# A change to a kernel

A Trainium2 kernel in Tile for eight cores. Each change is traced through the code before it is run; then its result is given, and at the end why.

## The inputs

From the reference program:

~~~python
kernel_name = 'mk_adaln_d1_jaxref_r8_065c93'
~~~

The reference program's inputs, by name, type and shape, before any split over the cores:

~~~text
L0_attn_hidden_states: bfloat16 [4, 1024, 128]
L0_attn_q_a: bfloat16 [16, 128, 64]
L0_attn_q_b: bfloat16 [16, 64, 8]
L0_attn_k_a: bfloat16 [16, 128, 64]
L0_attn_k_b: bfloat16 [16, 64, 8]
L0_attn_v_w: bfloat16 [128, 128]
L0_attn_v_b: bfloat16 [128]
L0_attn_o_w: bfloat16 [128, 128]
L0_attn_o_b: bfloat16 [128]
L0_ffn_gate_w: bfloat16 [128, 8]
L0_ffn_bias: bfloat16 [8]
L0_ffn_up_w: bfloat16 [8, 128, 512]
L0_ffn_up_b: bfloat16 [8, 512]
L0_ffn_down_w: bfloat16 [8, 512, 128]
L0_ffn_down_b: bfloat16 [8, 128]
L0_ffn_sw_up: bfloat16 [128, 512]
L0_ffn_sb_up: bfloat16 [512]
L0_ffn_sw_down: bfloat16 [512, 128]
L0_ffn_sb_down: bfloat16 [128]
L0_c: bfloat16 [4, 128]
L0_wmod: bfloat16 [128, 768]
~~~

## The kernel

This version passes the check below.

~~~python
import numpy as np
import concourse.bass as bass
import concourse.tile as tile
from concourse import mybir
BF = mybir.dt.bfloat16
F32 = mybir.dt.float32
I32 = mybir.dt.int32
AF = mybir.ActivationFunctionType
OP = mybir.AluOpType
AX = mybir.AxisListType
ET = mybir.EngineType
P = 128
H = 16
NE = 8
SCALE = float(1.0 / np.sqrt(8.0))
def input_shard_spec():
    return {
        "L0_attn_hidden_states": (("core_a", "core_b"), None, None),
        "L0_c": (("core_a", "core_b"), None),
    }
def bank_kinds(hf):
    kinds = []
    if hf == 1:
        for s in range(4):
            for jp in range(2):
                kinds.append([(s, 2 * jp, 2, 0, 256, 0, False)])
    b = 4 * hf
    for jp in range(2):
        kinds.append([(b, 2 * jp, 2, 0, 256, 0, True)])
    for jp in range(2):
        kinds.append([(b + 1, 2 * jp, 2, 64, 192, 0, True), (b + 3, 2 * jp, 2, 192, 64, 384, True)])
    kinds.append([(b + 2, 0, 4, 128, 128, 0, True)])
    return kinds
def kernel(tc, ins, outs):
    nc = tc.nc
    I = {k[3:]: v for k, v in ins.items()}
    out = outs[0]
    pid = nc.partition_id()
    par = nc.snap(pid % 2, min_val=0, max_val=1)
    mask_np = np.zeros((2, P, 64), np.float32)
    for c in range(2):
        for j in range(64):
            mask_np[c, : 4 * (j // 2) + 2 * c + j % 2 + 1, j] = 1.0
    mask_d = nc.inline_tensor(mask_np, name="maskc")
    with (
        tc.tile_pool(name="const", bufs=1) as cp,
        tc.tile_pool(name="work", bufs=2) as wp,
        tc.tile_pool(name="pt", bufs=4) as ptp,
        tc.tile_pool(name="small", bufs=4) as sp,
        tc.tile_pool(name="ps3", bufs=1, space=bass.MemoryType.PSUM) as ps3,
        tc.tile_pool(name="ps2", bufs=1, space=bass.MemoryType.PSUM) as ps2,
        tc.tile_pool(name="psY", bufs=2, space=bass.MemoryType.PSUM) as psY,
        tc.tile_pool(name="psM", bufs=1, space=bass.MemoryType.PSUM) as psM,
    ):
        def t3():
            return ps3.tile([P, 3, 512], F32, name="S3", tag="S3")
        def t2():
            return ps2.tile([P, 2, 512], F32, name="S2", tag="S2")
        def tY():
            return psY.tile([P, 512], F32, name="Y", tag="Y")
        def tM(shape=(P, 512), dt=F32):
            return psM.tile(list(shape), dt, name="M", tag="M")
        x_sb = cp.tile([P, 2, 4, P], BF, name="x_sb")
        xv = I["attn_hidden_states"][0].rearrange("(f p i) d -> f p i d", f=2, i=4)
        nc.sync.dma_start(out=x_sb[:, 0], in_=xv[0])
        c_col = cp.tile([P, 1], BF, name="c_col")
        nc.scalar.dma_start(out=c_col[:], in_=I["c"].rearrange("o k -> k o"))
        wmod = cp.tile([P, 768], BF, name="wmod")
        nc.scalar.dma_start(out=wmod[:], in_=I["wmod"][:, :])
        qa = cp.tile([P, H, 64], BF, name="qa")
        ka = cp.tile([P, H, 64], BF, name="ka")
        nc.sync.dma_start(out=ka[:], in_=I["attn_k_a"].rearrange("h d r -> d h r"))
        qb = cp.tile([P, 8, 16], BF, name="qb")
        kb = cp.tile([P, 8, 16], BF, name="kb")
        nc.vector.memset(kb[:], 0.0)
        nc.vector.memset(qb[:], 0.0)
        for (t_, nm) in ((kb, "attn_k_b"), (qb, "attn_q_b")):
            v_ = I[nm].rearrange("(p two) r e -> two r p e", two=2)
            for h2 in range(2):
                nc.gpsimd.dma_start(out=t_[64 * h2:64 * h2 + 64, :, 8 * h2:8 * h2 + 8], in_=v_[h2])
        nc.sync.dma_start(out=qa[:], in_=I["attn_q_a"].rearrange("h d r -> d h r"))
        ident = cp.tile([P, P], BF, name="ident")
        nc.gpsimd.memset(ident[:], 0.0)
        nc.gpsimd.affine_select(out=ident[:], in_=ident[:], compare_op=OP.not_equal, fill=1.0, base=0, pattern=[[-1, P]], channel_multiplier=1)
        vaug = [cp.tile([P, 4, H, 32], BF, name=f"vaug{f}") for f in range(2)]
        nc.gpsimd.memset(vaug[0][:], 1.0)
        vw = cp.tile([P, P], BF, name="vw")
        nc.sync.dma_start(out=vw[:], in_=I["attn_v_w"][:, :])
        mask = cp.tile([P, 64], BF, name="mask")
        nc.gpsimd.dma_start(out=mask[:], in_=mask_d[bass.ds(par, 1)].rearrange("o p j -> p (o j)"))
        nc.gpsimd.memset(vaug[1][:], 1.0)
        nc.sync.dma_start(out=x_sb[:, 1], in_=xv[1])
        ow = cp.tile([P, P], BF, name="ow")
        nc.sync.dma_start(out=ow[:], in_=I["attn_o_w"][:, :])
        vb_col = cp.tile([P, 1], BF, name="vb_col")
        nc.sync.dma_start(out=vb_col[:], in_=I["attn_v_b"].rearrange("(k o) -> k o", o=1))
        ob_col = cp.tile([P, 1], BF, name="ob_col")
        nc.sync.dma_start(out=ob_col[:], in_=I["attn_o_b"].rearrange("(k o) -> k o", o=1))
        gate_w = cp.tile([P, NE], BF, name="gate_w")
        nc.sync.dma_start(out=gate_w[:], in_=I["ffn_gate_w"][:, :])
        gbias_row = cp.tile([1, NE], BF, name="gbias_row")
        nc.sync.dma_start(out=gbias_row[:], in_=I["ffn_bias"].rearrange("(o e) -> o e", o=1))
        upw = cp.tile([P, NE + 1, 512], BF, name="upw")
        dnw = cp.tile([P, NE + 1, 4, P], BF, name="dnw")
        nc.sync.dma_start(out=upw[:, NE], in_=I["ffn_sw_up"][:, :])
        nc.sync.dma_start(out=dnw[:, NE], in_=I["ffn_sw_down"].rearrange("(p c) d -> p c d", c=4))
        upb = cp.tile([P, NE + 1, 4], BF, name="upb")
        nc.sync.dma_start(out=upb[:, 0:NE], in_=I["ffn_up_b"].rearrange("e (p c) -> p e c", c=4))
        nc.sync.dma_start(out=upb[:, NE], in_=I["ffn_sb_up"].rearrange("(p c) -> p c", c=4))
        dnb = cp.tile([1, NE + 1, 2, P], BF, name="dnb")
        for i in range(2):
            nc.sync.dma_start(out=dnb[:, 0:NE, i], in_=I["ffn_down_b"].rearrange("(o e) d -> o e d", o=1))
            nc.sync.dma_start(out=dnb[:, NE, i], in_=I["ffn_sb_down"].rearrange("(o d) -> o d", o=1))
        for e in range(0, NE, 2):
            nc.sync.dma_start(out=upw[:, e:e + 2], in_=I["ffn_up_w"][e:e + 2].rearrange("e d i -> d e i"))
            nc.sync.dma_start(out=dnw[:, e:e + 2], in_=I["ffn_down_w"][e:e + 2].rearrange("e (p c) d -> p e c d", c=4))
        ones = cp.tile([P, P], BF, name="ones")
        nc.vector.memset(ones[:], 1.0)
        silu = sp.tile([P, 1], F32, name="silu")
        nc.scalar.activation(silu[:], c_col[:], AF.Tanh, scale=0.5)
        nc.vector.tensor_scalar(silu[:], silu[:], 0.5, 0.5, OP.mult, OP.add)
        nc.vector.tensor_tensor(silu[:], silu[:], c_col[:], OP.mult)
        silu3 = cp.tile([P, 3], BF, name="silu3")
        for k in range(3):
            nc.vector.tensor_copy(silu3[:, k:k + 1], silu[:])
            if k < 2:
                nc.vector.tensor_tensor(silu[:], silu[:], silu3[:, k:k + 1], OP.subtract)
        mod_ps = tY()
        for k in range(6):
            nc.tensor.matmul(mod_ps[:, 3 * k:3 * k + 3], wmod[:, 128 * k:128 * k + 128], silu3[:], start=True, stop=True)
        mod = cp.tile([P, 6], F32, name="mod")
        nc.vector.tensor_reduce(mod[:], mod_ps[:, 0:18].rearrange("p (k t) -> p k t", t=3), AX.X, OP.add)
        cap1 = cp.tile([P, 2], F32, name="cap1")
        nc.vector.tensor_scalar_add(cap1[:], mod[:, 1:5:3], 1.0)
        def rsqrt(v, n):
            y = sp.tile([P, n], F32, name="rsq")
            t = sp.tile([P, n], F32, name="rsqt")
            nc.vector.tensor_scalar(y[:].bitcast(I32), v.bitcast(I32), 1, -1, OP.logical_shift_right, OP.bitwise_xor)
            nc.vector.tensor_scalar_add_int(y[:].bitcast(I32), y[:].bitcast(I32), 0x5F3759DF + 1)
            for _ in range(3):
                nc.vector.scalar_tensor_tensor(t[:], y[:], -0.5, y[:], OP.mult, OP.mult)
                nc.vector.tensor_tensor(t[:], t[:], v, OP.mult)
                nc.vector.scalar_tensor_tensor(y[:], t[:], 1.5, y[:], OP.add, OP.mult)
            return y
        def layernorm(src, n, dst):
            mv = sp.tile([P, n, 2], F32, name="mv")
            for s in range(n):
                st = sp.tile([P, 6], F32, name="st")
                nc.vector.bn_stats(st[:], src[:, s])
                nc.vector.bn_aggr(mv[:, s], st[:])
            ve = sp.tile([P, n], F32, name="ve")
            nc.vector.tensor_scalar_add(ve[:], mv[:, :, 1], 1e-5)
            r = rsqrt(ve[:], n)
            for s in range(n):
                nc.vector.tensor_scalar(dst[:, s], src[:, s], mv[:, s, 0:1], r[:, s:s + 1], OP.subtract, OP.mult)
        Wk = cp.tile([P, P], BF, name="Wk")
        Wq = cp.tile([P, 4, P], BF, name="Wq")
        nc.vector.memset(Wq[:], 0.0)
        def combine(a_, b_, pt, which):
            tp = pt.bitcast(BF) if False else pt
            for pr in range(8):
                nc.tensor.transpose(tp[:, pr], a_[:, 2 * pr:2 * pr + 2].rearrange("d h r -> d (h r)"), ident[:])
            aT = wp.tile([P, 8, P], BF, name="aT")
            nc.vector.tensor_copy(aT[:], tp[:])
            w_ps = tY()
            for pr in range(8):
                nc.tensor.matmul(w_ps[:, 16 * pr:16 * pr + 16], aT[:, pr], b_[:, pr], start=True, stop=True)
            if which == "k":
                nc.vector.tensor_copy(Wk[:], w_ps[:, 0:P])
            else:
                for j in range(4):
                    nc.vector.tensor_copy(
                        Wq[:, j].rearrange("d (i jj e) -> d i jj e", i=4, jj=4)[:, :, j],
                        w_ps[:, 0:P].rearrange("d (i jj e) -> d i jj e", i=4, jj=4)[:, :, j],
                    )
        hT = cp.tile([P, 1024], BF, name="hT")
        kT = [cp.tile([P, 512], BF, name=f"kT{f}") for f in range(2)]
        qT = [cp.tile([P, 4, 256], BF, name=f"qT{f}") for f in range(2)]
        vwT = cp.tile([P, P], BF, name="vwT")
        def prep(f):
            xh = cp.tile([P, 4, P], BF, name=f"xh{f}")
            layernorm(x_sb[:, f], 4, xh)
            yield
            tp = tM((P, 4, P), BF)
            for s in range(4):
                nc.tensor.transpose(tp[:, s], xh[:, s], ident[:])
            nc.vector.tensor_scalar(
                hT[:, 512 * f:512 * f + 512].rearrange("d (p i) -> d i p", i=4),
                tp[:], cap1[:, 0:1], mod[:, 0:1], OP.mult, OP.add)
            yield
            ps = tM()
            nc.tensor.matmul(ps[:], Wk[:], hT[:, 512 * f:512 * f + 512], start=True, stop=True)
            nc.vector.tensor_copy(kT[f][:], ps[:])
            yield
            own = hT[:, 512 * f:512 * f + 512].rearrange("d (p c i) -> d c p i", c=2, i=2)
            for jp in range(2):
                ps = tM()
                for jj in range(2):
                    nc.tensor.matmul(ps[:, 256 * jj:256 * jj + 256], Wq[:, 2 * jp + jj], own[:, bass.ds(par, 1)].rearrange("d c p i -> d (c p) i"), start=True, stop=True)
                nc.vector.tensor_copy(qT[f][:, 2 * jp:2 * jp + 2].rearrange("p j q -> p (j q)"), ps[:])
                yield
            ps = tM()
            for s in range(4):
                nc.tensor.matmul(ps[:, 128 * s:128 * s + 128], hT[:, 512 * f + 128 * s:512 * f + 128 * s + 128], vwT[:], start=True, stop=True)
            nc.vector.tensor_copy(vaug[f][:, :, :, 0:8], ps[:].rearrange("p (s h e) -> p s h e", s=4, h=H))
            yield
        p0 = prep(0)
        next(p0)
        combine(ka, kb, ps3.tile([P, 8, P], BF, name="tpk", tag="S3"), "k")
        combine(qa, qb, ps2.tile([P, 8, P], BF, name="tpq", tag="S2"), "q")
        tv = tY()
        tvb = psY.tile([P, P], BF, name="tvb", tag="Y")
        nc.tensor.transpose(tvb[:], vw[:], ident[:])
        nc.vector.tensor_copy(vwT[:], tvb[:])
        for _ in p0:
            pass
        gg = cp.tile([P, 2], F32, name="gg")
        owgT = cp.tile([P, P], BF, name="owgT")
        brow = cp.tile([1, 2, P], BF, name="brow")
        gb_bc = cp.tile([P, P], F32, name="gb_bc")
        def late_consts():
            sgn = sp.tile([P, 2], F32, name="sgn")
            m2 = mod[:, 2:6:3]
            nc.vector.scalar_tensor_tensor(gg[:], m2, -1.0, m2, OP.mult, OP.max)
            nc.vector.tensor_scalar(sgn[:], m2, 0.0, 2.0, OP.is_ge, OP.mult)
            nc.vector.tensor_scalar_add(sgn[:], sgn[:], -1.0)
            nc.vector.scalar_tensor_tensor(gg[:], gg[:], 0.25, sgn[:], OP.max, OP.mult)
            owg = cp.tile([P, P], BF, name="owg")
            nc.vector.tensor_scalar(owg[:], ow[:], gg[:, 0:1], None, OP.mult)
            obg = cp.tile([P, 1], BF, name="obg")
            nc.vector.tensor_tensor(obg[:], ob_col[:], gg[:, 0:1], OP.mult)
            dgb = cp.tile([P, P], BF, name="dgb")
            nc.vector.tensor_scalar(dgb[:], ident[:], gg[:, 1:2], None, OP.mult)
            tp = tM((P, P), BF)
            nc.tensor.transpose(tp[:], owg[:], ident[:])
            nc.vector.tensor_copy(owgT[:], tp[:])
            yield
            ps = tM()
            nc.tensor.matmul(ps[0:1, 0:P], vb_col[:], owgT[:], start=True, stop=False)
            nc.tensor.matmul(ps[0:1, 0:P], obg[:], ident[:], start=False, stop=True)
            nc.vector.tensor_copy(brow[:, 0], ps[0:1, 0:P])
            nc.vector.tensor_copy(brow[:, 1], ps[0:1, 0:P])
            yield
            ps = tM()
            nc.tensor.matmul(ps[:, 0:P], ones[:], dgb[:], start=True, stop=True)
            nc.vector.tensor_copy(gb_bc[:], ps[:, 0:P])
            yield
        Zall = cp.tile([P, 2, 2, H], F32, name="Zall")
        x1 = [cp.tile([P, 2, P], F32, name=f"x1{f}") for f in range(2)]
        h2T = [cp.tile([P, 2, P], BF, name=f"h2T{f}") for f in range(2)]
        wgt = [cp.tile([P, 2, NE], F32, name=f"wgt{f}") for f in range(2)]
        Ytiles = {}
        def chain(f):
            yT = wp.tile([P, 4, 256], BF, name="yT")
            for jp in range(2):
                nc.vector.tensor_copy(yT[:, 2 * jp:2 * jp + 2].rearrange("p j q -> p (j q)"), Ytiles[f][jp][:])
            yield
            yn = tM((P, 2, 4, P), BF)
            for i2 in range(2):
                for j in range(4):
                    nc.tensor.transpose(yn[:, i2, j], yT[:, j, i2:256:2], ident[:])
            ynr = yn[:].rearrange("p t j (i e) -> p t j i e", e=32)
            Z = Zall[:, f].rearrange("p t (i j) -> p t j i", j=4)
            rz = sp.tile([P, 2, 4, 4], F32, name="rz")
            ynat = wp.tile([P, 2, H, 8], BF, name="ynat")
            for t in range(2):
                nc.vector.tensor_copy(Z[:, t], ynr[:, t, :, :, 8])
                nc.vector.reciprocal(rz[:, t], Z[:, t])
                nc.vector.tensor_tensor(
                    ynat[:, t].rearrange("p (i j) e -> p j i e", j=4), ynr[:, t, :, :, 0:8],
                    rz[:, t].unsqueeze(3).to_broadcast([P, 4, 4, 8]), OP.mult)
            yield
            tp = tM((P, 2, P), BF)
            for t in range(2):
                nc.tensor.transpose(tp[:, t], ynat[:, t].rearrange("p h e -> p (h e)"), ident[:])
            ynT = wp.tile([P, 2, P], BF, name="ynT")
            nc.vector.tensor_copy(ynT[:], tp[:])
            yield
            o_ps = tM()
            nc.tensor.matmul(o_ps[:, 0:256], ones[0:1, :], brow[:].rearrange("o i d -> o (i d)"), start=True, stop=False, skip_group_check=True)
            for t in range(2):
                nc.tensor.matmul(o_ps[:, 128 * t:128 * t + 128], ynT[:, t], owgT[:], start=False, stop=(t == 1), skip_group_check=True)
            nc.vector.tensor_tensor(
                x1[f][:], o_ps[:, 0:256].rearrange("p (i d) -> p i d", i=2),
                x_sb[:, f].rearrange("p (c i) d -> p c i d", c=2)[:, bass.ds(par, 1)].rearrange("p c i d -> p (c i) d"), OP.add)
            xh2 = wp.tile([P, 2, P], BF, name="xh2")
            layernorm(x1[f], 2, xh2)
            yield
            tp = tM((P, 2, P), BF)
            for t in range(2):
                nc.tensor.transpose(tp[:, t], xh2[:, t], ident[:])
            nc.vector.tensor_scalar(h2T[f][:], tp[:], cap1[:, 1:2], mod[:, 3:4], OP.mult, OP.add)
            yield
            g_ps = tM()
            for t in range(2):
                nc.tensor.matmul(g_ps[:, 8 * t:8 * t + 8], h2T[f][:, t], gate_w[:], start=True, stop=False)
                nc.tensor.matmul(g_ps[:, 8 * t:8 * t + 8], ones[0:1, :], gbias_row[:], start=False, stop=True)
            sc = sp.tile([P, 2, NE], F32, name="sc")
            nc.scalar.activation(sc[:], g_ps[:, 0:16].rearrange("p (i e) -> p i e", i=2), AF.Tanh, scale=0.5)
            nc.vector.tensor_scalar(sc[:], sc[:], 0.5, 0.5, OP.mult, OP.add)
            m8 = sp.tile([P, 2, 8], F32, name="m8")
            for t in range(2):
                nc.vector.max(m8[:, t], sc[:, t])
            den = sp.tile([P, 2], F32, name="den")
            nc.vector.scalar_tensor_tensor(den[:], m8[:, :, 0], 1e-6, m8[:, :, 1], OP.add, OP.add)
            nc.vector.reciprocal(den[:], den[:])
            for t in range(2):
                nc.vector.scalar_tensor_tensor(wgt[f][:, t], sc[:, t], m8[:, t, 1:2], sc[:, t], OP.is_ge, OP.mult)
            nc.vector.tensor_tensor(wgt[f][:], wgt[f][:], den[:].unsqueeze(2).to_broadcast([P, 2, NE]), OP.mult)
            yield
        banks = [(f, kind, i) for f in range(2) for kind in bank_kinds(f) for i in range(4)]
        groups = []
        pos = 0
        while pos < len(banks):
            n = 3 if len(groups) % 2 == 0 else 2
            groups.append(banks[pos:pos + n])
            pos += n
        pts = {}
        def qk(g):
            grp = groups[g]
            S = t3() if g % 2 == 0 else t2()
            for pc in range(2):
                for b, (f, kind, i) in enumerate(grp):
                    if pc < len(kind):
                        s, j0, nj, q0, n, off, _ = kind[pc]
                        nc.tensor.matmul(
                            S[:, b, off:off + nj * n],
                            kT[s // 4][32 * i:32 * i + 32, 128 * (s % 4):128 * (s % 4) + 128],
                            qT[f][32 * i:32 * i + 32, j0:j0 + nj, q0:q0 + n],
                            start=True, stop=True)
            nb = len(grp)
            PT = ptp.tile([P, 3, 512], BF, name="PT")
            nc.scalar.activation(PT[:, 0:nb], S[:, 0:nb], AF.Exp, scale=SCALE)
            b = 0
            while b < nb:
                geo = [p[2:] for p in grp[b][1]]
                e = b + 1
                while e < nb and [p[2:] for p in grp[e][1]] == geo:
                    e += 1
                for (s, j0, nj, q0, n, off, diag) in grp[b][1]:
                    if diag:
                        v = PT[:, b:e, off:off + nj * n].rearrange("p b (j n) -> p b j n", n=n)[:, :, :, 0:64]
                        nc.vector.tensor_tensor(v, v, mask[:].unsqueeze(1).unsqueeze(1).to_broadcast([P, e - b, nj, 64]), OP.mult)
                b = e
            pts[g] = PT
        def pv(g):
            grp = groups[g]
            PT = pts.pop(g)
            for pc in range(2):
                for jj in range(4):
                    for b, (f, kind, i) in enumerate(grp):
                        if pc < len(kind) and jj < kind[pc][2]:
                            s, j0, nj, q0, n, off, _ = kind[pc]
                            j = j0 + jj
                            if f not in Ytiles:
                                Ytiles[f] = [tY(), tY()]
                            nc.tensor.matmul(
                                Ytiles[f][j // 2][32 * i:32 * i + 32, 256 * (j % 2) + q0:256 * (j % 2) + q0 + n],
                                vaug[s // 4][:, s % 4, 4 * i + j],
                                PT[:, b, off + jj * n:off + jj * n + n],
                                start=(s == 0 and j % 2 == 0), stop=False,
                                skip_group_check=True)
        def step(gens):
            while gens:
                try:
                    next(gens[0])
                    return
                except StopIteration:
                    gens.pop(0)
        n_a = 4 * len(bank_kinds(0))
        lastA = max(g for g, grp in enumerate(groups) if any(b[0] == 0 for b in grp))
        firstB = min(g for g, grp in enumerate(groups) if any(b[0] == 1 for b in grp))
        fill = [prep(1), late_consts()]
        acc = [cp.tile([P, 2, P], F32, name=f"acc{f}") for f in range(2)]
        mine = [cp.tile([P, 2, P], BF, name=f"mine{f}") for f in range(2)]
        every = [cp.tile([P, 8, 256], BF, name=f"every{f}") for f in range(2)]
        def expert(f, e, k):
            h2f = h2T[f][:].rearrange("d i t -> d (i t)")
            U = (t3() if k % 2 == 0 else t2())
            hact = wp.tile([P, 4, 256], BF, name="hact")
            for c in range(4):
                u = U[:, c // 2, 256 * (c % 2):256 * (c % 2) + 256]
                nc.tensor.matmul(u, upw[:, e, c:512:4], h2f, start=True, stop=True)
                nc.scalar.activation(hact[:, c], u, AF.Gelu, bias=upb[:, e, c:c + 1])
            return hact
        def expert_down(f, e, hact):
            d_ps = tY()
            nc.tensor.matmul(d_ps[:, 0:256], ones[0:1, :], dnb[:, e].rearrange("o i d -> o (i d)"), start=True, stop=False, skip_group_check=True)
            for c in range(4):
                for t in range(2):
                    nc.tensor.matmul(d_ps[:, 128 * t:128 * t + 128], hact[:, c, 128 * t:128 * t + 128], dnw[:, e, c], start=False, stop=(c == 3 and t == 1), skip_group_check=True)
            if e == NE:
                nc.vector.tensor_copy(acc[f][:], d_ps[:, 0:256].rearrange("p (i d) -> p i d", i=2))
            else:
                for t in range(2):
                    nc.vector.scalar_tensor_tensor(acc[f][:, t], d_ps[:, 128 * t:128 * t + 128], wgt[f][:, t, e:e + 1], acc[f][:, t], OP.mult, OP.add)
        def finish_half(f):
            mx = sp.tile([P, 2], F32, name="mx")
            nc.vector.tensor_reduce(mx[:], acc[f][:], AX.X, OP.max, apply_absolute_value=True)
            nc.vector.tensor_scalar_add(mx[:], mx[:], 1e-5)
            nc.vector.reciprocal(mx[:], mx[:])
            for t in range(2):
                nc.vector.scalar_tensor_tensor(acc[f][:, t], acc[f][:, t], mx[:, t:t + 1], gb_bc[:], OP.mult, OP.mult)
            nc.vector.tensor_tensor(mine[f][:], acc[f][:], x1[f][:], OP.add)
            with tc.collective(replica_groups=[list(range(8))], shared_outs=[every[f][:]], sems=1) as cc:
                (recv,) = cc.sems
                cc.remote_dma_broadcast_einops(every[f][:], mine[f][:].rearrange("p i d -> p (i d)"), remote_sem=recv, repeat="R p f -> S p R f")
                cc.wait_inc(recv, 16, acquire=[every[f][:]])
            nc.sync.dma_start(
                out=out.rearrange("b (f p c i) d -> f p b (c i d)", f=2, c=2, i=2)[f],
                in_=every[f][:].rearrange("p (b c) x -> p b (c x)", c=2))
        with tc.manual_schedule(engines={ET.PE}):
            qk(0)
            qk(1)
            for g in range(len(groups)):
                if g + 2 == firstB:
                    while fill:
                        step(fill)
                if g + 2 < len(groups):
                    qk(g + 2)
                pv(g)
                if g == lastA:
                    fill.append(chain(0))
                    step(fill)
                elif g > 0:
                    step(fill)
            while fill:
                step(fill)
            fill = [chain(1)]
            step(fill)
            order = [NE] + list(range(NE))
            pend = None
            for f in range(2):
                for k, e in enumerate(order):
                    ha = expert(f, e, k)
                    if pend is not None:
                        expert_down(*pend)
                        if pend[0] == 0 and f == 1:
                            finish_half(0)
                    pend = (f, e, ha)
                    step(fill)
                while fill:
                    step(fill)
            expert_down(*pend)
        finish_half(1)
~~~

## The check

Each version is built for the chip and then run in the instruction-level simulator with its race detector on. The run must end, and the outputs must be finite and agree with the reference within bounds. A version can fail by a data race, a semaphore race, a deadlock, NaN or inf, wrong values, a read of memory that it has not written, or a refusal by the build. The simulator fills memory that was never written with NaN and refuses most reads of bytes that still belong to an earlier tile. Tile gives a tile its slot at its first write; tiles of one tag take their slots in the order in which the code first writes them, while other ready work may be reordered; a deadlock over slots is found when the kernel is built. The race detector takes semaphore waits and drains, with what follows from them, as order. Queue order serves between TensorE's matmuls and transposes, except in the row-tile case below; on another engine it does not order a compute instruction's write after an earlier compute instruction's read, whatever the distance. It also counts as data races, when nothing orders them, two engines on one PSUM bank and 32-partition quadrant, reads included; two matmuls from different row tiles of one tiling mode into one bank and quadrant; and two Pool instructions in which different Q7 cores both read or both write the same 16 partitions, the cores being counted from each operand's start partition. A wait on an engine's compute instruction covers its earlier compute instructions. Most reads of SBUF or PSUM bytes last written under another tensor's name are refused, padding included.

## Change 1, to the kernel above

~~~diff
--- before.py
+++ after.py
@@ -47,48 +47,44 @@
         tc.tile_pool(name="work", bufs=2) as wp,
         tc.tile_pool(name="pt", bufs=4) as ptp,
         tc.tile_pool(name="small", bufs=4) as sp,
-        tc.tile_pool(name="ps3", bufs=1, space=bass.MemoryType.PSUM) as ps3,
-        tc.tile_pool(name="ps2", bufs=1, space=bass.MemoryType.PSUM) as ps2,
-        tc.tile_pool(name="psY", bufs=2, space=bass.MemoryType.PSUM) as psY,
-        tc.tile_pool(name="psM", bufs=1, space=bass.MemoryType.PSUM) as psM,
+        tc.tile_pool(name="ps", bufs=1, space=bass.MemoryType.PSUM) as ps,
     ):
+        def bank(b, shape=(P, 512), dt=F32, nb=1):
+            return ps.tile(list(shape), dt, name=f"b{b}", offset=2048 * b, bufs=1, tag=f"b{b}_{nb}")
         def t3():
-            return ps3.tile([P, 3, 512], F32, name="S3", tag="S3")
+            return bank(0, (P, 3, 512), nb=3)
         def t2():
-            return ps2.tile([P, 2, 512], F32, name="S2", tag="S2")
-        def tY():
-            return psY.tile([P, 512], F32, name="Y", tag="Y")
+            return bank(3, (P, 2, 512), nb=2)
         def tM(shape=(P, 512), dt=F32):
-            return psM.tile(list(shape), dt, name="M", tag="M")
+            return bank(7, shape, dt)
+        ms = tc.manual_schedule(engines={ET.PE, ET.DVE, ET.Activation})
+        ms.__enter__()
+        ident = cp.tile([P, P], BF, name="ident")
+        nc.gpsimd.memset(ident[:], 0.0)
+        nc.gpsimd.affine_select(out=ident[:], in_=ident[:], compare_op=OP.not_equal, fill=1.0, base=0, pattern=[[-1, P]], channel_multiplier=1)
         x_sb = cp.tile([P, 2, 4, P], BF, name="x_sb")
         xv = I["attn_hidden_states"][0].rearrange("(f p i) d -> f p i d", f=2, i=4)
         nc.sync.dma_start(out=x_sb[:, 0], in_=xv[0])
         c_col = cp.tile([P, 1], BF, name="c_col")
         nc.scalar.dma_start(out=c_col[:], in_=I["c"].rearrange("o k -> k o"))
+        ka = cp.tile([P, 8, P], BF, name="ka")
+        nc.sync.dma_start(out=ka[:], in_=I["attn_k_a"].rearrange("h (a i t) r -> (h a) i (t r)", i=8, t=2))
         wmod = cp.tile([P, 768], BF, name="wmod")
         nc.scalar.dma_start(out=wmod[:], in_=I["wmod"][:, :])
-        qa = cp.tile([P, H, 64], BF, name="qa")
-        ka = cp.tile([P, H, 64], BF, name="ka")
-        nc.sync.dma_start(out=ka[:], in_=I["attn_k_a"].rearrange("h d r -> d h r"))
-        qb = cp.tile([P, 8, 16], BF, name="qb")
-        kb = cp.tile([P, 8, 16], BF, name="kb")
-        nc.vector.memset(kb[:], 0.0)
-        nc.vector.memset(qb[:], 0.0)
+        qa = cp.tile([P, 8, P], BF, name="qa")
+        nc.sync.dma_start(out=qa[:], in_=I["attn_q_a"].rearrange("h (a i t) r -> (h a) i (t r)", i=8, t=2))
+        qb = cp.tile([P, H, 8], BF, name="qb")
+        kb = cp.tile([P, H, 8], BF, name="kb")
         for (t_, nm) in ((kb, "attn_k_b"), (qb, "attn_q_b")):
-            v_ = I[nm].rearrange("(p two) r e -> two r p e", two=2)
             for h2 in range(2):
-                nc.gpsimd.dma_start(out=t_[64 * h2:64 * h2 + 64, :, 8 * h2:8 * h2 + 8], in_=v_[h2])
-        nc.sync.dma_start(out=qa[:], in_=I["attn_q_a"].rearrange("h d r -> d h r"))
-        ident = cp.tile([P, P], BF, name="ident")
-        nc.gpsimd.memset(ident[:], 0.0)
-        nc.gpsimd.affine_select(out=ident[:], in_=ident[:], compare_op=OP.not_equal, fill=1.0, base=0, pattern=[[-1, P]], channel_multiplier=1)
+                nc.gpsimd.dma_start(out=t_[64 * h2:64 * h2 + 64], in_=I[nm].rearrange("h r e -> r h e"))
         vaug = [cp.tile([P, 4, H, 32], BF, name=f"vaug{f}") for f in range(2)]
         nc.gpsimd.memset(vaug[0][:], 1.0)
-        vw = cp.tile([P, P], BF, name="vw")
-        nc.sync.dma_start(out=vw[:], in_=I["attn_v_w"][:, :])
         mask = cp.tile([P, 64], BF, name="mask")
         nc.gpsimd.dma_start(out=mask[:], in_=mask_d[bass.ds(par, 1)].rearrange("o p j -> p (o j)"))
         nc.gpsimd.memset(vaug[1][:], 1.0)
+        vw = cp.tile([P, P], BF, name="vw")
+        nc.sync.dma_start(out=vw[:], in_=I["attn_v_w"][:, :])
         nc.sync.dma_start(out=x_sb[:, 1], in_=xv[1])
         ow = cp.tile([P, P], BF, name="ow")
         nc.sync.dma_start(out=ow[:], in_=I["attn_o_w"][:, :])
@@ -116,6 +112,35 @@
             nc.sync.dma_start(out=dnw[:, e:e + 2], in_=I["ffn_down_w"][e:e + 2].rearrange("e (p c) d -> p e c d", c=4))
         ones = cp.tile([P, P], BF, name="ones")
         nc.vector.memset(ones[:], 1.0)
+        Wk = cp.tile([P, P], BF, name="Wk")
+        Wq = cp.tile([P, 4, P], BF, name="Wq")
+        nc.vector.memset(Wq[:], 0.0)
+        def rsqrt(v, n):
+            y = sp.tile([P, n], F32, name="rsq")
+            t = sp.tile([P, n], F32, name="rsqt")
+            nc.vector.tensor_scalar(y[:].bitcast(I32), v.bitcast(I32), 1, -1, OP.logical_shift_right, OP.bitwise_xor)
+            nc.vector.tensor_scalar_add_int(y[:].bitcast(I32), y[:].bitcast(I32), 0x5F3759DF + 1)
+            for _ in range(2):
+                nc.vector.scalar_tensor_tensor(t[:], y[:], -0.5, y[:], OP.mult, OP.mult)
+                nc.vector.tensor_tensor(t[:], t[:], v, OP.mult)
+                nc.vector.scalar_tensor_tensor(y[:], t[:], 1.5, y[:], OP.add, OP.mult)
+            return y
+        def layernorm(src, n, dst, split=False):
+            mv = sp.tile([P, n, 2], F32, name="mv")
+            sts = []
+            for s in range(n):
+                st = sp.tile([P, 6], F32, name="st")
+                nc.vector.bn_stats(st[:], src[:, s])
+                sts.append(st)
+            for s in range(n):
+                nc.vector.bn_aggr(mv[:, s], sts[s][:])
+            ve = sp.tile([P, n], F32, name="ve")
+            nc.vector.tensor_scalar_add(ve[:], mv[:, :, 1], 1e-5)
+            r = rsqrt(ve[:], n)
+            for s in range(n):
+                d_ = dst[:, s].rearrange("p (t a) -> p a t", t=2) if split else dst[:, s]
+                s_ = src[:, s].rearrange("p (a t) -> p a t", t=2) if split else src[:, s]
+                nc.vector.tensor_scalar(d_, s_, mv[:, s, 0:1], r[:, s:s + 1], OP.subtract, OP.mult)
         silu = sp.tile([P, 1], F32, name="silu")
         nc.scalar.activation(silu[:], c_col[:], AF.Tanh, scale=0.5)
         nc.vector.tensor_scalar(silu[:], silu[:], 0.5, 0.5, OP.mult, OP.add)
@@ -125,95 +150,97 @@
             nc.vector.tensor_copy(silu3[:, k:k + 1], silu[:])
             if k < 2:
                 nc.vector.tensor_tensor(silu[:], silu[:], silu3[:, k:k + 1], OP.subtract)
-        mod_ps = tY()
+        mod_ps = bank(5)
         for k in range(6):
-            nc.tensor.matmul(mod_ps[:, 3 * k:3 * k + 3], wmod[:, 128 * k:128 * k + 128], silu3[:], start=True, stop=True)
+            w = wmod[:, 128 * k:128 * k + 128]
+            if k < 2:
+                for t in range(2):
+                    nc.tensor.matmul(mod_ps[64 * t:64 * t + 64, 3 * k:3 * k + 3], w[:, t:128:2], silu3[:], start=True, stop=True)
+            else:
+                nc.tensor.matmul(mod_ps[:, 3 * k:3 * k + 3], w, silu3[:], start=True, stop=True)
         mod = cp.tile([P, 6], F32, name="mod")
-        nc.vector.tensor_reduce(mod[:], mod_ps[:, 0:18].rearrange("p (k t) -> p k t", t=3), AX.X, OP.add)
         cap1 = cp.tile([P, 2], F32, name="cap1")
-        nc.vector.tensor_scalar_add(cap1[:], mod[:, 1:5:3], 1.0)
-        def rsqrt(v, n):
-            y = sp.tile([P, n], F32, name="rsq")
-            t = sp.tile([P, n], F32, name="rsqt")
-            nc.vector.tensor_scalar(y[:].bitcast(I32), v.bitcast(I32), 1, -1, OP.logical_shift_right, OP.bitwise_xor)
-            nc.vector.tensor_scalar_add_int(y[:].bitcast(I32), y[:].bitcast(I32), 0x5F3759DF + 1)
-            for _ in range(3):
-                nc.vector.scalar_tensor_tensor(t[:], y[:], -0.5, y[:], OP.mult, OP.mult)
-                nc.vector.tensor_tensor(t[:], t[:], v, OP.mult)
-                nc.vector.scalar_tensor_tensor(y[:], t[:], 1.5, y[:], OP.add, OP.mult)
-            return y
-        def layernorm(src, n, dst):
-            mv = sp.tile([P, n, 2], F32, name="mv")
-            for s in range(n):
-                st = sp.tile([P, 6], F32, name="st")
-                nc.vector.bn_stats(st[:], src[:, s])
-                nc.vector.bn_aggr(mv[:, s], st[:])
-            ve = sp.tile([P, n], F32, name="ve")
-            nc.vector.tensor_scalar_add(ve[:], mv[:, :, 1], 1e-5)
-            r = rsqrt(ve[:], n)
-            for s in range(n):
-                nc.vector.tensor_scalar(dst[:, s], src[:, s], mv[:, s, 0:1], r[:, s:s + 1], OP.subtract, OP.mult)
-        Wk = cp.tile([P, P], BF, name="Wk")
-        Wq = cp.tile([P, 4, P], BF, name="Wq")
-        nc.vector.memset(Wq[:], 0.0)
-        def combine(a_, b_, pt, which):
-            tp = pt.bitcast(BF) if False else pt
-            for pr in range(8):
-                nc.tensor.transpose(tp[:, pr], a_[:, 2 * pr:2 * pr + 2].rearrange("d h r -> d (h r)"), ident[:])
-            aT = wp.tile([P, 8, P], BF, name="aT")
-            nc.vector.tensor_copy(aT[:], tp[:])
-            w_ps = tY()
-            for pr in range(8):
-                nc.tensor.matmul(w_ps[:, 16 * pr:16 * pr + 16], aT[:, pr], b_[:, pr], start=True, stop=True)
-            if which == "k":
-                nc.vector.tensor_copy(Wk[:], w_ps[:, 0:P])
-            else:
-                for j in range(4):
-                    nc.vector.tensor_copy(
-                        Wq[:, j].rearrange("d (i jj e) -> d i jj e", i=4, jj=4)[:, :, j],
-                        w_ps[:, 0:P].rearrange("d (i jj e) -> d i jj e", i=4, jj=4)[:, :, j],
-                    )
         hT = cp.tile([P, 1024], BF, name="hT")
         kT = [cp.tile([P, 512], BF, name=f"kT{f}") for f in range(2)]
         qT = [cp.tile([P, 4, 256], BF, name=f"qT{f}") for f in range(2)]
         vwT = cp.tile([P, P], BF, name="vwT")
-        def prep(f):
-            xh = cp.tile([P, 4, P], BF, name=f"xh{f}")
-            layernorm(x_sb[:, f], 4, xh)
-            yield
-            tp = tM((P, 4, P), BF)
+        xh = [cp.tile([P, 4, P], BF, name=f"xh{f}") for f in range(2)]
+        def to_hT(f, tp, eng):
             for s in range(4):
-                nc.tensor.transpose(tp[:, s], xh[:, s], ident[:])
-            nc.vector.tensor_scalar(
-                hT[:, 512 * f:512 * f + 512].rearrange("d (p i) -> d i p", i=4),
-                tp[:], cap1[:, 0:1], mod[:, 0:1], OP.mult, OP.add)
-            yield
-            ps = tM()
-            nc.tensor.matmul(ps[:], Wk[:], hT[:, 512 * f:512 * f + 512], start=True, stop=True)
-            nc.vector.tensor_copy(kT[f][:], ps[:])
-            yield
+                nc.tensor.transpose(tp[:, s], xh[f][:, s], ident[:])
+            dst = hT[:, 512 * f:512 * f + 512].rearrange("d (p i) -> d i p", i=4)
+            if eng == "act":
+                nc.scalar.activation(dst, tp[:], AF.Identity, bias=mod[:, 0:1], scale=cap1[:, 0:1])
+            else:
+                nc.vector.tensor_scalar(dst, tp[:], cap1[:, 0:1], mod[:, 0:1], OP.mult, OP.add)
+        def copy(eng, dst, src):
+            if eng == "act":
+                nc.scalar.copy(dst, src)
+            else:
+                nc.vector.tensor_copy(dst, src)
+        def to_kT(f, pt, eng):
+            nc.tensor.matmul(pt[:], Wk[:], hT[:, 512 * f:512 * f + 512], start=True, stop=True)
+            copy(eng, kT[f][:], pt[:])
+        def to_qT(f, jp, pt, eng):
             own = hT[:, 512 * f:512 * f + 512].rearrange("d (p c i) -> d c p i", c=2, i=2)
-            for jp in range(2):
-                ps = tM()
-                for jj in range(2):
-                    nc.tensor.matmul(ps[:, 256 * jj:256 * jj + 256], Wq[:, 2 * jp + jj], own[:, bass.ds(par, 1)].rearrange("d c p i -> d (c p) i"), start=True, stop=True)
-                nc.vector.tensor_copy(qT[f][:, 2 * jp:2 * jp + 2].rearrange("p j q -> p (j q)"), ps[:])
-                yield
-            ps = tM()
+            for jj in range(2):
+                nc.tensor.matmul(pt[:, 256 * jj:256 * jj + 256], Wq[:, 2 * jp + jj], own[:, bass.ds(par, 1)].rearrange("d c p i -> d (c p) i"), start=True, stop=True)
+            copy(eng, qT[f][:, 2 * jp:2 * jp + 2].rearrange("p j q -> p (j q)"), pt[:])
+        def to_v(f, pt, eng):
             for s in range(4):
-                nc.tensor.matmul(ps[:, 128 * s:128 * s + 128], hT[:, 512 * f + 128 * s:512 * f + 128 * s + 128], vwT[:], start=True, stop=True)
-            nc.vector.tensor_copy(vaug[f][:, :, :, 0:8], ps[:].rearrange("p (s h e) -> p s h e", s=4, h=H))
-            yield
-        p0 = prep(0)
-        next(p0)
-        combine(ka, kb, ps3.tile([P, 8, P], BF, name="tpk", tag="S3"), "k")
-        combine(qa, qb, ps2.tile([P, 8, P], BF, name="tpq", tag="S2"), "q")
-        tv = tY()
-        tvb = psY.tile([P, P], BF, name="tvb", tag="Y")
-        nc.tensor.transpose(tvb[:], vw[:], ident[:])
+                nc.tensor.matmul(pt[:, 128 * s:128 * s + 128], hT[:, 512 * f + 128 * s:512 * f + 128 * s + 128], vwT[:], start=True, stop=True)
+            copy(eng, vaug[f][:, :, :, 0:8], pt[:].rearrange("p (s h e) -> p s h e", s=4, h=H))
+        def low_rank_T(a_, pt, eng):
+            for i in range(8):
+                nc.tensor.transpose(pt[:, i], a_[:, i], ident[:])
+            aT = wp.tile([P, P, 8], BF, name="aT")
+            copy(eng, aT[:].rearrange("r m i -> r i m"), pt[:])
+            return aT
+        def combine(aT, b_, pt):
+            for h in range(H):
+                for t in range(2):
+                    nc.tensor.matmul(
+                        pt[64 * t:64 * t + 64, 8 * h:8 * h + 8],
+                        aT[64 * t:64 * t + 64, 8 * h:8 * h + 8].rearrange("r a i -> r (a i)"),
+                        b_[64 * t:64 * t + 64, h], start=True, stop=True)
+        layernorm(x_sb[:, 0], 4, xh[0], split=True)
+        nc.vector.tensor_reduce(mod[:], mod_ps[:, 0:18].rearrange("p (k t) -> p k t", t=3), AX.X, OP.add)
+        nc.vector.tensor_scalar_add(cap1[:], mod[:, 1:5:3], 1.0)
+        aTk = low_rank_T(ka, bank(0, (P, 8, P), BF), "act")
+        wk_ps = bank(2)
+        combine(aTk, kb, wk_ps)
+        nc.vector.tensor_copy(Wk[:], wk_ps[:, 0:P])
+        aTq = low_rank_T(qa, bank(1, (P, 8, P), BF), "act")
+        to_hT(0, bank(6, (P, 4, P), BF), "dve")
+        wq_ps = bank(3)
+        combine(aTq, qb, wq_ps)
+        for j in range(4):
+            nc.vector.tensor_copy(
+                Wq[:, j].rearrange("d (i jj e) -> d i jj e", i=4, jj=4)[:, :, j],
+                wq_ps[:, 0:P].rearrange("d (i jj e) -> d i jj e", i=4, jj=4)[:, :, j],
+            )
+        to_kT(0, bank(7), "act")
+        to_qT(0, 0, bank(5), "dve")
+        to_qT(0, 1, bank(6), "act")
+        tvb = bank(4, (P, P), BF)
+        for t in range(2):
+            nc.tensor.transpose(tvb[64 * t:64 * t + 64], vw[:, t:128:2], ident[:])
         nc.vector.tensor_copy(vwT[:], tvb[:])
-        for _ in p0:
-            pass
+        def prep1():
+            layernorm(x_sb[:, 1], 4, xh[1], split=True)
+            yield
+            yield
+            to_hT(1, tM((P, 4, P), BF), "dve")
+            yield
+            to_qT(1, 0, tM(), "dve")
+            yield
+            to_qT(1, 1, tM(), "dve")
+            yield
+        def prep1b():
+            to_kT(1, tM(), "dve")
+            yield
+            to_v(1, tM(), "dve")
+            yield
         gg = cp.tile([P, 2], F32, name="gg")
         owgT = cp.tile([P, P], BF, name="owgT")
         brow = cp.tile([1, 2, P], BF, name="brow")
@@ -331,6 +358,10 @@
             nb = len(grp)
             PT = ptp.tile([P, 3, 512], BF, name="PT")
             nc.scalar.activation(PT[:, 0:nb], S[:, 0:nb], AF.Exp, scale=SCALE)
+            pts[g] = PT
+        def masks(g):
+            grp = groups[g]
+            PT, nb = pts[g], len(groups[g])
             b = 0
             while b < nb:
                 geo = [p[2:] for p in grp[b][1]]
@@ -342,7 +373,6 @@
                         v = PT[:, b:e, off:off + nj * n].rearrange("p b (j n) -> p b j n", n=n)[:, :, :, 0:64]
                         nc.vector.tensor_tensor(v, v, mask[:].unsqueeze(1).unsqueeze(1).to_broadcast([P, e - b, nj, 64]), OP.mult)
                 b = e
-            pts[g] = PT
         def pv(g):
             grp = groups[g]
             PT = pts.pop(g)
@@ -353,7 +383,7 @@
                             s, j0, nj, q0, n, off, _ = kind[pc]
                             j = j0 + jj
                             if f not in Ytiles:
-                                Ytiles[f] = [tY(), tY()]
+                                Ytiles[f] = [bank(5), bank(6)]
                             nc.tensor.matmul(
                                 Ytiles[f][j // 2][32 * i:32 * i + 32, 256 * (j % 2) + q0:256 * (j % 2) + q0 + n],
                                 vaug[s // 4][:, s % 4, 4 * i + j],
@@ -370,21 +400,25 @@
         n_a = 4 * len(bank_kinds(0))
         lastA = max(g for g, grp in enumerate(groups) if any(b[0] == 0 for b in grp))
         firstB = min(g for g, grp in enumerate(groups) if any(b[0] == 1 for b in grp))
-        fill = [prep(1), late_consts()]
+        fill = [prep1(), prep1b(), late_consts()]
         acc = [cp.tile([P, 2, P], F32, name=f"acc{f}") for f in range(2)]
         mine = [cp.tile([P, 2, P], BF, name=f"mine{f}") for f in range(2)]
         every = [cp.tile([P, 8, 256], BF, name=f"every{f}") for f in range(2)]
+        ndown = [0]
         def expert(f, e, k):
             h2f = h2T[f][:].rearrange("d i t -> d (i t)")
-            U = (t3() if k % 2 == 0 else t2())
             hact = wp.tile([P, 4, 256], BF, name="hact")
-            for c in range(4):
-                u = U[:, c // 2, 256 * (c % 2):256 * (c % 2) + 256]
-                nc.tensor.matmul(u, upw[:, e, c:512:4], h2f, start=True, stop=True)
-                nc.scalar.activation(hact[:, c], u, AF.Gelu, bias=upb[:, e, c:c + 1])
+            for c2 in range(2):
+                U = bank((2 * k + c2) % 5, (P, 2, 256))
+                for c1 in range(2):
+                    nc.tensor.matmul(U[:, c1], upw[:, e, 2 * c2 + c1:512:4], h2f, start=True, stop=True)
+                for c1 in range(2):
+                    c = 2 * c2 + c1
+                    nc.scalar.activation(hact[:, c], U[:, c1], AF.Gelu, bias=upb[:, e, c:c + 1])
             return hact
         def expert_down(f, e, hact):
-            d_ps = tY()
+            d_ps = bank(5 + ndown[0] % 2)
+            ndown[0] += 1
             nc.tensor.matmul(d_ps[:, 0:256], ones[0:1, :], dnb[:, e].rearrange("o i d -> o (i d)"), start=True, stop=False, skip_group_check=True)
             for c in range(4):
                 for t in range(2):
@@ -409,37 +443,43 @@
             nc.sync.dma_start(
                 out=out.rearrange("b (f p c i) d -> f p b (c i d)", f=2, c=2, i=2)[f],
                 in_=every[f][:].rearrange("p (b c) x -> p b (c x)", c=2))
-        with tc.manual_schedule(engines={ET.PE}):
-            qk(0)
-            qk(1)
-            for g in range(len(groups)):
-                if g + 2 == firstB:
-                    while fill:
-                        step(fill)
-                if g + 2 < len(groups):
-                    qk(g + 2)
-                pv(g)
-                if g == lastA:
-                    fill.append(chain(0))
+        for g in range(2):
+            qk(g)
+        to_v(0, bank(7), "dve")
+        masks(0)
+        for g in range(len(groups)):
+            if g + 2 == firstB:
+                while len(fill) > 2:
                     step(fill)
-                elif g > 0:
-                    step(fill)
+            if g + 2 < len(groups):
+                qk(g + 2)
+            if g + 1 < len(groups):
+                masks(g + 1)
+            pv(g)
+            if g == lastA:
+                fill.append(chain(0))
+                next(fill[-1])
+            else:
+                step(fill)
+        while fill:
+            step(fill)
+        fill = [chain(1)]
+        step(fill)
+        order = [NE] + list(range(NE))
+        pend = None
+        k = 0
+        for f in range(2):
+            for e in order:
+                ha = expert(f, e, k)
+                k += 1
+                if pend is not None:
+                    expert_down(*pend)
+                    if pend[:2] == (0, NE - 1):
+                        finish_half(0)
+                pend = (f, e, ha)
+                step(fill)
             while fill:
                 step(fill)
-            fill = [chain(1)]
-            step(fill)
-            order = [NE] + list(range(NE))
-            pend = None
-            for f in range(2):
-                for k, e in enumerate(order):
-                    ha = expert(f, e, k)
-                    if pend is not None:
-                        expert_down(*pend)
-                        if pend[0] == 0 and f == 1:
-                            finish_half(0)
-                    pend = (f, e, ha)
-                    step(fill)
-                while fill:
-                    step(fill)
-            expert_down(*pend)
+        expert_down(*pend)
         finish_half(1)
+        ms.__exit__(None, None, None)
~~~

### Trace

1. The diff, hunk by hunk.
- Four PSUM pools become one pool `ps` with `bank(b, ...)`: fixed `offset=2048 * b`, tag `b{b}_{nb}`, bufs 1. `t3` covers banks 0-2, `t2` 3-4, `tM` 7; Y and `d_ps` use 5 and 6.
- `manual_schedule` over PE, DVE and Activation now spans the whole body.
- `ka`, `qa`, `kb`, `qb` get new layouts; the `kb`/`qb` memsets go; ident moves earlier.
- `rsqrt` drops to 2 passes; `layernorm` keeps its `st` tiles live and gains `split`.
- `mod_ps` rows for k<2, `Wk`, `Wq` and `vwT` rows are permuted.
- `prep` becomes helpers plus `prep1`/`prep1b`.
- Masks leave `qk`; fill order changes; experts use `bank((2 * k + c2) % 5)`.
- `finish_half(1)` moves inside the manual region.

2. PSUM space and shapes. The top tile is bank 7, ending at 8 × 2048 = 16384 bytes, exactly the partition. `t3` is 3 × 2048 from 0; `t2` is 2 × 2048 from 6144 to 10240. `(P, 8, P)` BF is 2048 bytes, and U `(P, 2, 256)` F32 is 2048. No matmul output crosses a bank.

3. Weight layout. `"h (a i t) r -> (h a) i (t r)"`: h=16, a=8, i=8, t=2, so d = 16a+2i+t. The partition step is 1024 elements for both h and a; the shape is [128, 8, 128]. Transposing slice i gives `pt[(t r), i, (h a)]`, and `aT` holds [(t r), m, i]. The stationary operand `aT[64t:64t+64, 8h:8h+8]` is [64, (a i)=64], with column a·8+i = d//2. Output row 64t + d//2, column 8h+e, is the sum over r for head h. Thus `Wk` rows are in order (parity, d//2), with columns (h e) as before.

4. Do other hT-side operands share that order? The split layernorm sends source 2a+t to 64t+a. `mod_ps[64 * t:64 * t + 64, ...]` uses `w[:, t:128:2]`, so row 64t+j is channel 2j+t, for k=0 and 1. These feed `mod[:, 0:1]` and `cap1[:, 0:1]`. `vw[:, t:128:2]` transposed into rows 64t permutes `vwT` identically. Columns 2 to 5, used by `late_consts` and the second norm, stay natural, and the `x1` norm leaves split False. Every contraction over d pairs the same orders.

5. Are `kb`, `qb` fully written without memsets? Shape [128, 16, 8]; two DMAs, each into `t_[64 * h2:64 * h2 + 64]`, fill both halves with [64, 16, 8]. No byte is left. `Wq` still has its memset before the four diagonal copies.

6. Row tiles in `combine`. t=0 runs rows 0-63 into partitions 0-63; t=1 runs rows 64-127 into 64-127. They share a bank but write quadrants 0-1 and 2-3. The check counts two row tiles of one tiling mode only in one bank and quadrant; row and column starts are at 0/64 and match. All 128 columns are written before `wk_ps[:, 0:P]`. The later `qk` row tiles in banks 2 and 3 depend on DVE's reads of `wk_ps` and `wq_ps`, which separate them.

7. `tvb`: each transpose takes [128, 64] with step 2 and the 128-wide identity, producing [64, 128] BF at partitions 0 and 64. Unit-step runs of 128 elements are even and word-aligned, so the 2-byte transposed pairs land correctly. Nothing accumulates in `mod_ps` either: every matmul there is a single start/stop group, so one `first_mm` clearing another's bits loses no data.

8. Does `st` overrun its slots? n=4 keeps four live before the four `bn_aggr`; the `small` pool has bufs=4. The next call's first `st` waits on an aggregation already earlier in DVE order. Fits exactly.

9. rsqrt accuracy: the seed error of about 3.4% goes to about 0.17%, then to about 5e-6. That is far below bf16 rounding.

10. Could fixed program order with one slot per bank deadlock? The test is whether any tile is first written before the preceding occupant's last read in the code. Setup: bank 5 `mod_ps` is reduced before `to_qT(0, 0, ...)`; bank 6 `to_hT` is read before `to_qT(0, 1, ...)`; bank 7 `to_kT` before `to_v`. Banks 0, 1, 2 are read before `qk(0)`, and 3, 4 before `qk(1)`. Each bank-7 tile in the generators is written and last read between two yields. No inversion here.

11. The main loop. 20 + 52 = 72 banks make 29 groups; the first 20 end exactly at group 7, so lastA=7, firstB=8. Steps at g=0..5: LN, empty, hT, qT 0, qT 1, then `to_kT(1)`, popping `prep1`. At g=6 `len(fill)` is 2; `qk(8)` reads `qT[1]` and `kT[0]`, both written. g=6 runs `to_v(1)`. At g=7 `next(fill[-1])` copies `Ytiles[0]` out of banks 5 and 6 before `pv(8)` opens `Ytiles[1]` there. From g=8 come three `late_consts` steps, then the rest of `chain(0)`, which thus finds `owgT` and `brow` written.

12. Masks. `masks(0)` precedes the loop; iteration g does `qk(g+2)`, `masks(g+1)`, `pv(g)`. Each PT is exponentiated, masked, then used. Live PT tiles: g, g+1, g+2, three of four slots. At g=28 both guards are false. `to_v(0)` precedes `pv(0)`.

13. Experts. Banks for k=0 are 0, 1; k=1: 2, 3; k=2: 4, 0; k=17: 34%5=4, 35%5=0. Each previous U was read by its Gelu pair. Group 28 uses `t3`, read by Exp earlier. First `d_ps` is bank 5, after `chain(1)`'s copy segment; then 6 and 5 alternate, each read by DVE before reuse. `hact`: k and k+1 live, two slots. `chain(1)` is drained before f=1 experts. `pend[:2] == (0, NE - 1)` matches once, after expert 7 of half 0 is added into `acc[0]`.

14. Do overlapping tags such as `b0_3` and `b0_1`/`b2_1` get ordered by address? The allocator's treatment of `offset` is not printed. The lines show no contrary evidence: every overlap has its readers earlier in code order, so honouring the overlap costs no cycle. For instance, `nc.vector.tensor_copy(Wk[:], wk_ps[:, 0:P])` precedes `qk(0)`.

15. `finish_half(1)` under the manual region follows `expert_down(*pend)`, so DVE order has `acc[1]` complete first; the collective lines themselves are unchanged.

16. No fault was found. The riskiest new access is `t3()` overlaying banks 0-2 formerly held under other tags, closed in code order by the copies of `aT` and `Wk`. The permutation closes with the matching split in norm, modulation and weights. The forecast is a pass, with the remaining doubt on the fixed-offset allocation.

Verdict before the run: it passes the check (chance of passing: 80 in 100).

### Result

The version passed the check.

## Why change 1 passed

A near version deadlocked:

~~~text
concourse.bass_interp.DeadlockException: Deadlock detected!
Tile b5_610 (needed by I-612, InstMatmult from kernel.py::389) is waiting for a slot of tag 'b5_1' of pool 'ps' (bufs=1); all of that tag's slots are held by b5_409.
If the tiles on a line above must be live at the same time, raise bufs= for their tag or give some of them another tag.
If tiles on the same bytes must be live at the same time, give one of them other bytes, for example with offset= or a larger ring window.
Core 0, ins I-613, InstMatmult from kernel.py::389 deadlocked waiting for instruction I-612, InstMatmult from kernel.py::389 to start in instruction I-613
[cut]
~~~

From that version to this one:

~~~diff
--- before.py
+++ after.py
@@ -228,6 +228,4 @@
         nc.vector.tensor_copy(vwT[:], tvb[:])
         def prep1():
-            to_v(0, bank(7), "dve")
-            yield
             layernorm(x_sb[:, 1], 4, xh[1], split=True)
             yield
@@ -448,4 +446,5 @@
         for g in range(2):
             qk(g)
+        to_v(0, bank(7), "dve")
         masks(0)
         for g in range(len(groups)):
@@ -460,5 +459,7 @@
             if g == lastA:
                 fill.append(chain(0))
-            step(fill)
+                next(fill[-1])
+            else:
+                step(fill)
         while fill:
             step(fill)
~~~

The weak place is the hand-over of banks 5 and 6 at group 8. `pv(8)` opens `Ytiles[1]` with `[bank(5), bank(6)]`, each tag having one slot, and only the first segment of `chain(0)` frees `Ytiles[0]`. In the passing version `next(fill[-1])` at `g == lastA` (7) puts those two copies in the code before `pv(8)`, although `late_consts` still stands ahead of `chain(0)` in `fill`.

The near version ran `step(fill)` there, which drops the spent `prep1b` and advances `late_consts`, not `chain(0)`. With PE and DVE in manual order, the second `late_consts` step then puts its matmuls behind `pv(8)` on PE, and its `brow` copies ahead of the Y copies on DVE. `pv(8)` waits for the slot, DVE waits for those matmuls, and the slot waits for DVE. The other moved line, `to_v(0, bank(7), "dve")`, has no part in this deadlock: in the near version it came after `pv(0)`, which would have read `vaug[0]` holding only the memset's ones, a separate fault that the deadlock hid.

The message fits: b5_610 is wanted by I-612 while b5_409 holds the only slot. The holder is likely `Ytiles[0][0]`, which the message does not name; the one id between b5_610 and I-612 leaves room for the second tile of the pair.

The rule, from message and code: a one-slot tag's next tile needs its predecessor's last read to be reachable without it. In the earlier kernel `while fill` emptied the list before group 8, and DVE was not in manual order.

On a chip. No chip run of this version is shown, and a pass in the simulator leaves that open.

The trace in hindsight. Step 11 decided it: it lists `late_consts` still pending from g=8, yet `next(fill[-1])` at g=7 copies `Ytiles[0]` out before `pv(8)`. The recount agrees: 20 + 52 = 72 banks, 29 groups, lastA=7, firstB=8.

Step 10 supplied the test that the near version fails. Step 16 ranked the bank 0-2 overlay as riskiest, while the near run points at banks 5 and 6, which step 11 had closed.

Step 14 rested on the unprinted treatment of `offset`; the pass settles that this use of overlapping tags builds and runs clean in the simulator.

To carry over. When one-slot PSUM tags are combined with manual order on several engines and filler generators, find which generator each step really advances, and check that the old tile's last read comes before the next tile's first write without depending on it.
